# A change to a kernel

A Trainium2 kernel in raw Bass. Each change is traced through the code before it is run; then its result is given, and at the end why.

## The kernel

This version passes the check below. Parts that the changes do not touch are left out, as marked.

~~~python
from contextlib import ExitStack
import concourse.bass as bass
from concourse import mybir
ALU = mybir.AluOpType
ACT = mybir.ActivationFunctionType
AX_X = mybir.AxisListType.X
F32 = mybir.dt.float32
F32R = mybir.dt.float32r
BF16 = mybir.dt.bfloat16
F16 = mybir.dt.float16
U8 = mybir.dt.uint8
I16 = mybir.dt.int16
I32 = mybir.dt.int32
P = 128
EPS = 1e-5
ACT_LEVELS = 15.0
WGT_LEVELS = 7.0
BELOW_ONE = 1.0 - 2.0**-24
S_SCALE, S_WA, S_AA, S_AA2 = range(4)
C_RSC, C_RWA, C_RAA, C_RAA2, C_QIN, C_SUP0, C_SUP, C_OUT0, C_OUT, C_W, C_IQ, C_IQ2, C_NEG = range(13)
W_MEAN, W_D, W_SQ, W_ND, W_VAR, W_ROOT, W_SCALE, W_BIAS = range(8)
LOW_SUM = -32768.0
SPARSE = (9, 11, 13, 15)
LISTS = 8
PICKED = 48
def gnn_kernel(nc, x, adj, adj_t, adj_u, adj_g, weight, pairs, wq_t, bq, wk_t, bk, is_pair, sup_d, at_d, out):
    N, D = x.shape
    T = N // P
    KD = D // P
    GT = 4
    G = T // GT
    CHUNK = T * P
    PIECE = CHUNK // 4
    NE = pairs.shape[0]
    EP = next(p for p in range(P, 0, -1) if NE % p == 0)
    EC = NE // EP
    HEADS = 8
    DK = D // HEADS
    EARLY = 2
    AHEAD = 8
    SLOTS = 4
    WARM_SUMS, WARM_FIRST, WARM_T = 16, 4, (18, 0)
    RAW = 5
    PARTS = 2
    RING = 4
    S = len(SPARSE)
    BLOCKS = LISTS * PICKED // P
    SPAN = N // LISTS
    HALF = CHUNK // 2
    dense_late = [t for t in range(GT, T) if t not in SPARSE]
    ND = GT + len(dense_late)
    WIDE = 2
    POOL_LO = [0] + list(range(10, 4 * (GT + 1)))
    VECTOR_LO = [p for p in range(4 * (GT + 1)) if p not in POOL_LO]
    ctx = ExitStack()
    with ctx:
        def sb(name, shape, dt):
            return ctx.enter_context(nc.sbuf_tensor(name, shape, dt))
        def ps(name, shape, dt):
            return ctx.enter_context(nc.psum_tensor(name, shape, dt))
        def align(at):
            return (at + 31) // 32 * 32
        def over(name, shape, dt, at):
            return nc.alloc_sbuf_tensor_at(name, shape, dt, offset=at)
        def sem(name):
            return ctx.enter_context(nc.semaphore(name))
        x_sb = sb("x_sb", [P, T, D], F32)
        sup_at = align(nc.sbuf_base)
        sup = sb("sup", [P, T, D], F32R)
        raw_at = align(nc.sbuf_base)
        raw = sb("raw", [P, RAW + 2, CHUNK], F32)
# ... lines 72 to 74 left out
        wide = sb("wide", [P, WIDE, BLOCKS * D], F32R)
# ... lines 76 to 80 left out
        w_q_at = align(nc.sbuf_base)
# ... lines 82 to 112 left out
        nb = sb("nb", [P, T], F32)
        junk = over("junk", [P, CHUNK], U8, w_i_at)
        early_junk = ring[:, 2, :]
        narrow = over("narrow", [P, S, BLOCKS * D], F16, w_q_at)
        rest = over("rest", [P, S, (BLOCKS + 1) * P], F32R, raw_at + (RAW + 1) * CHUNK * 4)
        high = over("high", [P, 2, (BLOCKS + 1) * P], F16, w_i_at + CHUNK)
        members = over("members", [P, SPAN], F32, w_at)
        found = over("found", [P, PICKED], F32, w_at + 4 * SPAN)
# ... lines 121 to 143 left out
        psT_i = [acc[4][:, :].bitcast(I16)[:, 0:D], acc[5][:, :].bitcast(I16)[:, 0:D]]
        first_ln = [(0, 1), (1, 1)] + [(t, 2) for t in range(2, T, 2)]
        second_ln = [(0, GT)] + [(t, 1) for t in range(GT, T)]
        second_roots = [(0, GT), (4, 4), (8, 2), (10, 2)] + [(t, 1) for t in range(12, T)]
        FIRST = len(first_ln)
        x_loads = [(0, 1), (1, 1), (2, 2)] + [(g * GT, GT) for g in range(1, G)]
        x_in = [sem(f"x_in{n}") for n in range(len(x_loads))]
# ... lines 151 to 171 left out
        wide_ready = sem("wide_ready")
# ... lines 173 to 256 left out
        def ws(i):
            return w_sm[:, i:i + 1]
        def wait_h(eng, j):
            if j < EARLY:
                eng.wait_ge(hq_ready, j + 1)
            else:
                eng.wait_ge(h_ready, j - EARLY + 1)
        def wait_hT(eng, j):
            if j == 0:
                eng.wait_ge(hqT_ready, 1)
            else:
                eng.wait_ge(hqT_bounded, j)
        def wait_lo_piece(eng, p):
            if p in POOL_LO:
                eng.wait_ge(lo_by_pool, POOL_LO.index(p) + 1)
            else:
                eng.wait_ge(lo_piece, VECTOR_LO.index(p) + 1)
        def wait_hi(eng, k):
            if k <= GT:
                eng.wait_ge(hi_piece, 4 * (k + 1))
            else:
                eng.wait_ge(hi_ready, k - GT)
        def wait_lo(eng, k):
            if k <= GT:
                for p in range(4 * k, 4 * k + 4):
                    wait_lo_piece(eng, p)
            else:
                eng.wait_ge(lo_ready, k - GT)
        def base_at(i):
            return base[:, 1 + S + i:2 + S + i]
        def ordinal(t):
            return GT + dense_late.index(t)
        def tile_of(k):
            return k if k < GT else dense_late[k - GT]
        def wait_part_free(eng, k):
            if PARTS <= k < PARTS + GT - 1:
                eng.wait_ge(chunk_used, k - PARTS + 1)
            elif k >= PARTS:
                eng.wait_ge(acc_done, tile_of(k - PARTS) + 1)
        def half_slot(n):
            return n % 4
        def half_place(n):
            b = half_slot(n)
            return raw[:, RAW + b // 2, b % 2 * HALF:(b % 2 + 1) * HALF]
        def picked(n):
            return raw[:, RAW, n * (BLOCKS + 1) * P:(n + 1) * (BLOCKS + 1) * P]
        def load_half(eng, n):
            if n >= 4:
                eng.wait_ge(flagged, n - 3)
            cols = slice(n % 2 * HALF, (n % 2 + 1) * HALF)
            eng.dma_start(half_place(n), adj_t[SPARSE[n // 2], :, cols]).then_inc(half_in[half_slot(n)], 16)
        def wait_used(eng, n):
            eng.wait_ge(acc_done, SPARSE[n] + 1)
        halves = [slice(0, D // 2), slice(D // 2, D)]
        last_halves = [(acc[(T - 1) % 8], halves[0]), (acc[(T - 3) % 8], halves[1])]
        def first_no(t):
            return next(n + 1 for n, (a, m) in enumerate(first_ln) if a <= t < a + m)
        def second_no(t):
            return next(n + 1 for n, (a, m) in enumerate(second_ln) if a <= t < a + m)
        def root_no(t):
            return next(n + 1 for n, (a, m) in enumerate(second_roots) if a <= t < a + m)
        block = ctx.enter_context(nc.Block())
        def general(eng):
            eng.wait_ge(flag_ready, 1)
            return eng.If(eng.value_load(flag[0:1, 0:1]) > 0)
        def one_ahead(eng, *sems):
            for s, step in sems:
                eng.sem_inc(s, step)
        @block.sync
        def _(sp):
            def load_x(n):
                a, m = x_loads[n]
                sp.dma_start(x_sb[:, a:a + m, :],
                             x[a * P:(a + m) * P, :].rearrange("(t p) d -> p t d", p=P)).then_inc(x_in[n], 16)
            def load_w(k):
                sp.dma_start(w_sb[:, k, :], weight[k * P:(k + 1) * P, :]).then_inc(w_in[k], 16)
            def load_adj(k):
                if k >= RAW:
                    wait_lo(sp, k - RAW)
                    sp.wait_ge(screened, k - RAW + 1)
                sp.dma_start(raw[:, k % RAW, :], adj_t[tile_of(k)]).then_inc(adj_in[k % RAW], 16)
            def load_own(n):
                t = SPARSE[n]
                sp.wait_ge(flagged, 2 * S)
                sp.dma_start(picked(n)[:, BLOCKS * P:], adj_t[t, :, t * P:(t + 1) * P]).then_inc(own_in[n], 16)
            def store_sup(g):
                sp.wait_ge(sup_h_ready, 4 * g + 4)
                sp.dma_start(sup_d[1 + 4 * g * P:1 + (4 * g + 4) * P, :].rearrange("(i p) d -> p i d", p=P),
                             sup_h[:, 4 * g:4 * g + 4, :]).then_inc(sup_stored, 16)
            def store(t):
                if t < T - 1:
                    sp.wait_ge(out_ready, t + 1)
                else:
                    sp.wait_ge(last_out_ready, 2)
                cols = slice(0, D) if t < T - 1 else halves[1]
                sp.dma_start(out[t * P:(t + 1) * P, cols], ring[:, t % RING, cols]).then_inc(out_stored[t % RING], 16)
# ... lines 353 to 362 left out
            load_adj(GT + 1)
            sp.dma_start(sup_d[0:1, :], sup_h[0:1, 0, :]).then_inc(sup_stored, 16)
            for g in range(3):
                store_sup(g)
            load_adj(GT + 2)
            store_sup(3)
            for n in range(S):
                load_own(n)
            load_adj(GT + 3)
            load_adj(GT + 4)
            for k in range(GT + 5, ND):
                load_adj(k)
            for t in range(T - 1):
                store(t)
            sp.wait_ge(flag_ready, 1)
            met = sp.value_load(flag[0:1, 0:1])
            store(T - 1)
            for b in range(RING):
                sp.wait_ge(out_stored[b], 16 * (T // RING + (b == (T - 1) % RING)))
            with sp.If(met > 0):
# ... lines 383 to 385 left out
                with sp.Fori(0, T) as t:
                    sp.wait_ge(g_x1, t + 1)
                    sp.dma_start(raw[:, 2, :], adj_u[bass.ds(t * P, P), :]).then_inc(g_adj_in, 16)
                sp.dma_start(wqT_sb[:, :, :], wq_t.rearrange("(k p) o -> p k o", p=P)).then_inc(g_weights_in, 16)
                sp.dma_start(wkT_sb[:, :, :], wk_t.rearrange("(k p) o -> p k o", p=P)).then_inc(g_weights_in, 16)
# ... lines 391 to 394 left out
                with sp.Fori(0, T) as t:
                    sp.dma_start(is_pair[bass.ds(t * P, P), :], raw[:, 0, :]).then_inc(g_pairs_zero, 16)
                sp.wait_ge(g_scattered, 16 * EC)
                with sp.Fori(0, T) as t:
                    sp.wait_ge(g_attn_ready, t + 1)
                    sp.dma_start(raw[:, 0, :], is_pair[bass.ds(t * P, P), :]).then_inc(g_rows_in, 16)
                    sp.dma_start(raw[:, 1, :], adj[bass.ds(t * P, P), :]).then_inc(g_rows_in, 16)
                    sp.wait_ge(g_out_ready, t + 2)
                    sp.dma_start(out[bass.ds(t * P, P), :], out_stage).then_inc(g_out_stored, 16)
                sp.wait_ge(g_out_stored, 16 * T + 16)
        @block.scalar
        def _(act):
            def split_piece(p):
                k, q = p // 4, p % 4
                if q == 0:
                    act.wait_ge(adj_in[k % RAW], 16 * (k // RAW + 1))
                    wait_part_free(act, k)
                cols = slice(q * PIECE, (q + 1) * PIECE)
                nc.scalar.activation(hi[:, k % PARTS, cols], raw[:, k % RAW, cols], ACT.Copy,
                                     accum_out=low[:, p:p + 1]).then_inc(hi_piece, 1)
            def split_hi(k):
                act.wait_ge(adj_in[k % RAW], 16 * (k // RAW + 1))
                wait_part_free(act, k)
                at = 4 * (GT + 1) + k - GT - 1
                nc.scalar.activation(hi[:, k % PARTS, :], raw[:, k % RAW, :], ACT.Copy,
                                     accum_out=low[:, at:at + 1]).then_inc(hi_ready, 1)
            def screen_ones(k):
                act.wait_ge(adj_in[k % RAW], 16 * (k // RAW + 1))
                if k:
                    act.wait_ge(screened, k)
                nc.scalar.activation(junk[:, :], raw[:, k % RAW, :], ACT.Relu, bias=below[:, :],
                                     accum_out=screen[:, k:k + 1]).then_inc(screened, 1)
            def relu1(j):
                act.wait_ge(nm_ready, first_no(j))
                nc.scalar.activation(ring[:, j % RING, :], x_sb[:, j, :], ACT.Relu, bias=nm[:, j:j + 1],
                                     scale=cn[:, C_QIN:C_QIN + 1]).then_inc(relu_ready, 1)
            def copy_T(j):
                act.wait_ge(hqT_in_psum, j + 1)
                nc.scalar.activation(h_qT[:, j % 2, :], psT_i[j % 2], ACT.Copy).then_inc(hqT_ready, 1)
            def round_h(j):
                act.wait_ge(nb_ready, first_no(j) - EARLY)
                if j >= SLOTS:
                    act.wait_ge(hqT_in_psum, j - SLOTS + 1)
                nc.scalar.activation(h_i[:, j % SLOTS, :], x_sb[:, j, :], ACT.Identity, bias=nb[:, j:j + 1],
                                     scale=rs[:, j:j + 1]).then_inc(h_ready, 1)
            def relu_sup(j):
                act.wait_ge(sup_in_psum, j + 1)
                if j >= 2:
                    act.wait_ge(sup_ready, j - 1)
                nc.scalar.activation(z_sup[:, j % 2, :], ps_S[j % 2][:, :], ACT.Relu,
                                     scale=cn[:, C_SUP:C_SUP + 1]).then_inc(z_ready, 1)
            def split_high(n):
                act.wait_ge(own_in[n], 16)
                act.wait_ge(rows_in[n], 16 * BLOCKS)
                if n >= 2:
                    wait_used(act, n - 2)
                nc.scalar.activation(high[:, n % 2, :], picked(n), ACT.Copy).then_inc(high_ready, 1)
            def widen(n):
                act.wait_ge(sup_in[n], 16 * BLOCKS)
                if n >= WIDE:
                    wait_used(act, n - WIDE)
                nc.scalar.activation(wide[:, n % WIDE, :], narrow[:, n, :], ACT.Copy).then_inc(wide_ready, 1)
            def store_lists():
                act.wait_ge(found_ready, 2)
                act.dma_start(at_d.rearrange("y (q s) -> q y s", s=PICKED), found_at[0:S * LISTS, :, :]).then_inc(at_out, 16)
            def load_lists():
                act.wait_ge(at_out, 16)
                for y in range(2):
                    act.dma_start(at_sb[:, y, :].rearrange("p (n j) -> p n j", j=BLOCKS),
                                  at_d[y].rearrange("(n p j) -> p n j", n=S, j=BLOCKS)).then_inc(at_in, 16)
            def relu2(t):
                act.wait_ge(var_ready, FIRST - EARLY + second_no(t))
                if t >= RING:
                    act.wait_ge(out_stored[t % RING], 16 * (t // RING))
                nc.scalar.activation(ring[:, t % RING, :], x_sb[:, t, :], ACT.Relu, bias=mv[:, t, 0:1],
                                     scale=-1.0).then_inc(yp_ready, 1)
            def round_w(k):
                nc.scalar.activation(w_i[:, k, :], w_sb[:, k, 0:D], ACT.Identity, bias=ws(W_BIAS),
                                     scale=ws(W_SCALE)).then_inc(w_rounded, 1)
            def sums(t):
                act.wait_ge(x_in[t], 16)
                if t:
                    act.wait_ge(x_squared, t)
                nc.scalar.activation(early_junk, x_sb[:, t, :], ACT.Copy, accum_out=xs[:, t, 0:1]).then_inc(x_summed, 1)
                act.wait_ge(x_mean, t + 1)
                nc.scalar.activation(early_junk, x_sb[:, t, :], ACT.Square, bias=xm[:, t:t + 1],
                                     accum_out=xs[:, t, 1:2]).then_inc(x_squared, 1)
# ... lines 482 to 500 left out
            for j in range(4, T + 2):
                if j <= T:
                    relu_sup(j - 1)
                if j < 8:
                    load_half(act, j - 4)
                elif 11 <= j < 15:
                    load_half(act, j - 7)
                for t in (j + 1, j + 2):
                    if t < T and (t < AHEAD and t == j + 1 or t >= AHEAD and t == j + 2):
                        round_h(t)
                if j < T - 2:
                    split_piece(j)
                elif j <= T:
                    split_piece(2 * j - T + 2)
                    split_piece(2 * j - T + 3)
                if j in (8, 10):
                    k = 3 if j == 8 else GT
                    act.dma_start(raw[:, k, :], adj_t[k]).then_inc(adj_in[k], 16)
                if j == 10:
                    act.wait_ge(const_ready, 3)
# ... lines 521 to 528 left out
            load_lists()
            screen_ones(4)
            screen_ones(5)
            screen_ones(6)
            split_hi(7)
            screen_ones(7)
            screen_ones(8)
            split_hi(8)
            for t in range(GT):
                relu2(t)
            split_high(0)
            widen(0)
            split_hi(ordinal(10))
# ... lines 542 to 546 left out
            split_hi(ordinal(12))
            relu2(6)
            relu2(7)
            relu2(8)
            split_hi(ordinal(14))
            relu2(9)
            split_high(2)
            widen(2)
            screen_ones(10)
            relu2(10)
            relu2(11)
            screen_ones(11)
            split_high(3)
            widen(3)
            relu2(12)
            relu2(13)
            relu2(14)
            act.wait_ge(last_out_ready, 1)
# ... lines 565 to 588 left out
        def _(pool):
# ... lines 590 to 596 left out
            def centre(n, a, m):
                pool.wait_ge(var_ready, n - EARLY)
                nc.gpsimd.tensor_scalar(nm[:, a:a + m], mv[:, a:a + m, 0], -1.0, None, ALU.mult).then_inc(nm_ready, 1)
            def mean_of_sum(t):
                pool.wait_ge(x_summed, t + 1)
                nc.gpsimd.tensor_scalar(xm[:, t:t + 1], xs[:, t, 0:1], -1.0 / D, None, ALU.mult).then_inc(x_mean, 1)
                pool.wait_ge(x_mean, t + 1)
                pool.wait_ge(qin_ready, 1)
                nc.gpsimd.tensor_scalar(nm[:, t:t + 1], xm[:, t:t + 1], cn[:, C_QIN:C_QIN + 1], None, ALU.mult).then_inc(nm_ready, 1)
            def var_of_squares(t):
                pool.wait_ge(x_squared, t + 1)
                nc.gpsimd.tensor_scalar(ve[:, t:t + 1], xs[:, t, 1:2], 1.0 / D, EPS, ALU.mult, ALU.add).then_inc(x_var, 1)
                pool.wait_ge(x_var, t + 1)
            def inverse_root(a, m):
                nc.gpsimd.tensor_tensor(rs[:, a:a + m], ve[:, a:a + m], minus_half[:, 0:m], ALU.pow).then_inc(r_ready, 1)
            def cc(i):
                return cn[:, i:i + 1]
            def scs(i):
                return w_sb[:, 0, D + i:D + i + 1]
            def lo_of_piece(p):
                pool.wait_ge(hi_piece, p + 1)
                k, q = p // 4, p % 4
                cols = slice(q * PIECE, (q + 1) * PIECE)
                nc.gpsimd.tensor_tensor(lo[:, k % PARTS, cols], raw[:, k % RAW, cols], hi[:, k % PARTS, cols],
                                        ALU.subtract).then_inc(lo_by_pool, 1)
            pool.wait_ge(w_in[0], 16)
            nc.gpsimd.tensor_scalar(cc(C_IQ), scs(S_AA), 1.0 / ACT_LEVELS, None, ALU.mult).then_inc(const_part, 1)
            nc.gpsimd.tensor_scalar(cc(C_SUP0), scs(S_AA), 1.0 / WGT_LEVELS, scs(S_WA), ALU.mult,
                                    ALU.mult).then_inc(const_part, 1)
# ... lines 626 to 630 left out
            inverse_root(0, 1)
            nc.gpsimd.tensor_scalar(cc(C_W), cc(C_RWA), WGT_LEVELS, None, ALU.mult).then_inc(consts_ready, 1)
            pool.wait_ge(const_part, 2)
            nc.gpsimd.tensor_tensor(cc(C_SUP), cc(C_SUP0), cc(C_RAA2), ALU.mult).then_inc(consts_ready, 1)
# ... lines 635 to 639 left out
            lo_of_piece(0)
            for n in range(EARLY + 1, FIRST + 1):
                a, m = first_ln[n - 1]
                centre(n, a, m)
                inverse_root(a, m)
                pool.wait_ge(nm_ready, n)
                pool.wait_ge(r_ready, n)
                nc.gpsimd.tensor_tensor(nb[:, a:a + m], nm[:, a:a + m], rs[:, a:a + m], ALU.mult).then_inc(nb_ready, 1)
                if a == 4:
# ... lines 649 to 653 left out
                    for n in range(1, S):
                        nc.gpsimd.tensor_scalar(base[:, 1 + n:2 + n], base[:, 1:2], float(n * LISTS), -float(LISTS * SPAN),
                                                ALU.is_ge, ALU.mult).then_inc(base_ready, 1)
                    nc.gpsimd.tensor_scalar(base_at(0), base[:, 1:2], float(SPAN), None, ALU.mult).then_inc(base_ready, 1)
                if a == 8:
                    nc.gpsimd.iota(node.rearrange("p n (l e) -> p n l e", e=2), pattern=[[0, S], [0, LISTS], [P, 2]], base=1,
                                   channel_multiplier=1, allow_small_or_imprecise_dtypes=True).then_inc(node_part, 1)
                    pool.wait_ge(node_part, 1)
                    for own in range(S):
                        nc.gpsimd.memset(node[:, own, SPARSE[own]:SPARSE[own] + 1], 0.0).then_inc(node_ready, 1)
                if a == 6:
                    for i in range(1, S):
                        pool.wait_ge(base_ready, 1 + S + i)
                        nc.gpsimd.tensor_tensor(base_at(i), base_at(i - 1), base[:, 1 + i:2 + i],
                                                ALU.add).then_inc(base_ready, 1)
            for p in POOL_LO[1:]:
                lo_of_piece(p)
            nc.gpsimd.tensor_tensor(cc(C_OUT0), cc(C_RSC), scs(S_SCALE), ALU.mult).then_inc(const_part, 1)
            pool.wait_ge(const_part, 3)
# ... lines 673 to 676 left out
            def gather_rows(n):
                if n == 0:
                    pool.wait_ge(at_in, 32)
                    pool.wait_ge(flagged, 2 * S)
                for j in range(BLOCKS):
                    nc.gpsimd.indirect_dma_start(
                        picked(n)[:, j * P:(j + 1) * P], None, adj_g,
                        bass.IndirectOffsetOnAxis(ap=at_sb[:, 0, n * BLOCKS + j:n * BLOCKS + j + 1], axis=0),
                    ).then_inc(rows_in[n], 16)
            def gather_sup(n):
                if n == 0:
                    pool.wait_ge(sup_stored, 16 * 5)
                    pool.wait_ge(sup_ready, T)
                for j in range(BLOCKS):
                    nc.gpsimd.indirect_dma_start(
                        narrow[:, n, j * D:(j + 1) * D], None, sup_d,
                        bass.IndirectOffsetOnAxis(ap=at_sb[:, 1, n * BLOCKS + j:n * BLOCKS + j + 1], axis=0),
                    ).then_inc(sup_in[n], 16)
            def second_root(n):
                t, m = second_roots[n]
                pool.wait_ge(var_ready, FIRST - EARLY + second_no(t + m - 1))
                inverse_root(t, m)
            gather_rows(0)
            gather_sup(0)
            second_root(0)
            gather_rows(1)
            gather_sup(1)
            second_root(1)
            gather_rows(2)
            gather_sup(2)
            second_root(2)
            gather_rows(3)
            gather_sup(3)
            for n in range(3, len(second_roots) - 1):
                second_root(n)
            pool.wait_ge(last_var, 1)
            nc.gpsimd.tensor_tensor(rs[:, T - 1:T], mv[:, T - 1, 1:2], minus_half[:, 0:1], ALU.pow).then_inc(r_ready, 1)
            with general(pool):
                pool.wait_ge(first_stored, 1)
                pool.wait_ge(g_var, 1)
                nc.gpsimd.tensor_tensor(rs[:, :], ve[:, :], minus_half[:, :], ALU.pow).then_inc(g_root, 1)
                nc.gpsimd.memset(raw[:, 0, :], 0.0).then_inc(g_zeroed, 1)
                nc.gpsimd.iota(iota[:, :], pattern=[[1, N]], base=0, channel_multiplier=0,
                               allow_small_or_imprecise_dtypes=True).then_inc(g_iota, 1)
# ... lines 721 to 735 left out
        STEPS = 8 + 4 * HEADS - 1
        MASKED = 3e38
        DIAGONAL = 1e-7
# ... lines 739 to 777 left out
                def chain(ins):
                    done[0] += 1
                    ins.then_inc(g_chain, 1)
                    dve.wait_ge(g_chain, t * STEPS + done[0])
# ... lines 782 to 819 left out
        def _(dve):
            done = [0]
            def step(ins):
                done[0] += 1
                ins.then_inc(dve_chain, 1)
                return done[0]
            def chain(ins):
                dve.wait_ge(dve_chain, step(ins))
            def cc(i):
                return cn[:, i:i + 1]
            def scs(i):
                return w_sb[:, 0, D + i:D + i + 1]
            def first_constants():
                dve.wait_ge(w_in[0], 16)
                chain(nc.vector.reciprocal(cn[:, C_RSC:C_RAA2 + 1], w_sb[:, 0, D:D + 4]))
                nc.vector.tensor_scalar(cc(C_QIN), cc(C_RAA), ACT_LEVELS, None, ALU.mult).then_inc(qin_ready, 1)
            def wait_x(t):
                for n, (a, m) in enumerate(x_loads):
                    if a == t:
                        dve.wait_ge(x_in[n], 16)
            def stats(t):
                return nc.vector.bn_stats(st[:, t, :], x_sb[:, t, :])
            def mean_var(after, a, m):
                dve.wait_ge(dve_chain, after)
                for t in range(a, a + m):
                    ins = nc.vector.bn_aggr(mv[:, t, :], st[:, t, :])
                return step(ins)
            def variance(after, a, m):
                dve.wait_ge(dve_chain, after)
                nc.vector.tensor_scalar(ve[:, a:a + m], mv[:, a:a + m, 1], EPS, None, ALU.add).then_inc(var_ready, 1)
            def variance_in_steps(after, a, m):
                dve.wait_ge(dve_chain, after)
                nc.vector.tensor_scalar(ve[:, a:a + m], mv[:, a:a + m, 1], EPS, cc(C_IQ2), ALU.add,
                                        ALU.mult).then_inc(var_ready, 1)
            def normalise(n, last):
                variance_in_steps(mean_var(step(last), *first_ln[n - 1]), *first_ln[n - 1])
            def quantise_h(j):
                dve.wait_ge(relu_ready, j + 1)
                dve.wait_ge(r_ready, first_no(j))
                nc.vector.tensor_scalar(h_i[:, j % SLOTS, :], ring[:, j % RING, :], rs[:, j:j + 1], ACT_LEVELS, ALU.mult,
                                        ALU.min).then_inc(hq_ready, 1)
            def bound_hT(j):
                dve.wait_ge(hqT_in_psum, j + 1)
                if j >= 2:
                    dve.wait_ge(sup_in_psum, j - 1)
                nc.vector.tensor_scalar(h_qT[:, j % 2, :], psT_i[j % 2], 0.0, ACT_LEVELS, ALU.max, ALU.min).then_inc(hqT_bounded, 1)
            def quantise_sup(i):
                dve.wait_ge(z_ready, i + 1)
                nc.vector.tensor_scalar(sup_h[:, i, :], z_sup[:, i % 2, :], ACT_LEVELS, None, ALU.min).then_inc(sup_h_ready, 1)
                nc.vector.tensor_scalar(sup[:, i, :], z_sup[:, i % 2, :], ACT_LEVELS, None, ALU.min).then_inc(sup_ready, 1)
            def lo_of_piece(p):
                k, q = p // 4, p % 4
                dve.wait_ge(hi_piece, p + 1)
                cols = slice(q * PIECE, (q + 1) * PIECE)
                nc.vector.tensor_tensor(lo[:, k % PARTS, cols], raw[:, k % RAW, cols],
                                        hi[:, k % PARTS, cols], ALU.subtract).then_inc(lo_piece, 1)
            def flag_half(n):
                dve.wait_ge(half_in[half_slot(n)], 16 * (n // 4 + 1))
                nc.vector.tensor_reduce(most[:, n // 2, n % 2 * T // 2:(n % 2 + 1) * T // 2],
                                        half_place(n).rearrange("p (k i) -> p k i", i=P), AX_X, ALU.max,
                                        apply_absolute_value=True).then_inc(flagged, 1)
            def list_values():
                dve.wait_ge(node_ready, S)
                dve.wait_ge(flagged, 2 * S)
                nc.vector.scalar_tensor_tensor(
                    value.rearrange("p e (n l) -> p e n l", n=S), most.rearrange("p n (l e) -> p e n l", e=2), 0.0,
                    node.rearrange("p n (l e) -> p e n l", e=2), ALU.is_gt, ALU.mult).then_inc(value_ready, 1)
                nc.vector.tensor_reduce(beyond[:, 0:1], most.rearrange("p n k -> p (n k)"), AX_X,
                                        ALU.max).then_inc(beyond_ready, 1)
            def take_members():
                dve.wait_ge(listed, 1)
                nc.vector.tensor_copy(members[0:S * LISTS, :], psL[0:S * LISTS, :]).then_inc(members_in, 1)
                dve.wait_ge(members_in, 1)
            def find_places():
                rows = slice(0, S * LISTS)
                dve.wait_ge(base_ready, 1 + 2 * S)
                nc.vector.tensor_scalar(found_at[rows, 0, :], found[rows, :], base[rows, 0:1], None,
                                        ALU.add).then_inc(found_ready, 1)
                nc.vector.tensor_scalar(found_at[rows, 1, :], found[rows, :], base_at(S - 1)[rows, :], None,
                                        ALU.add).then_inc(found_ready, 1)
            def find(r):
                rows, cols = slice(0, S * LISTS), slice(8 * r, 8 * r + 8)
                chain(nc.vector.max(found[rows, cols], members[rows, :]))
                if r == PICKED // 8 - 1:
                    find_places()
                chain(nc.vector.match_replace(members[rows, :], found[rows, cols], members[rows, :], 0.0))
                if r == PICKED // 8 - 1:
                    nc.vector.tensor_reduce(beyond[rows, 1:2], members[rows, :], AX_X, ALU.max).then_inc(beyond_ready, 1)
            def split_rest(n):
                dve.wait_ge(high_ready, n + 1)
                nc.vector.tensor_tensor(rest[:, n, :], picked(n), high[:, n % 2, :],
                                        ALU.subtract).then_inc(rest_ready, 1)
            def split_lo(k):
                wait_hi(dve, k)
                nc.vector.tensor_tensor(lo[:, k % PARTS, :], raw[:, k % RAW, :], hi[:, k % PARTS, :],
                                        ALU.subtract).then_inc(lo_ready, 1)
            def result(t):
                dve.wait_ge(yp_ready, t + 1)
                dve.wait_ge(r_ready, FIRST + root_no(t))
                nc.vector.scalar_tensor_tensor(ring[:, t % RING, :], ring[:, t % RING, :], rs[:, t:t + 1], x_sb[:, t, :],
                                               ALU.mult, ALU.subtract).then_inc(out_ready, 1)
            def last_result(t):
                n = FIRST + len(second_roots)
                dve.wait_ge(out_stored[t % RING], 16 * (t // RING))
                relu_at = step(nc.vector.tensor_scalar(ring[:, t % RING, :], x_sb[:, t, :], mv[:, t, 0:1], 0.0,
                                                       ALU.subtract, ALU.max))
                dve.wait_ge(r_ready, n)
                dve.wait_ge(dve_chain, relu_at)
                for cols in halves:
                    nc.vector.scalar_tensor_tensor(ring[:, t % RING, cols], ring[:, t % RING, cols], rs[:, t:t + 1], x_sb[:, t, cols],
                                                   ALU.mult, ALU.add).then_inc(last_out_ready, 1)
            def w_stats(k):
                dve.wait_ge(w_in[k], 16)
                return nc.vector.bn_stats(w_st[:, k, :], w_sb[:, k, 0:D])
            def round_w(k):
                nc.vector.tensor_scalar(w_i[:, k, :], w_sb[:, k, 0:D], ws(W_MEAN), ws(W_SCALE), ALU.subtract,
                                        ALU.mult).then_inc(dve_chain, 1)
                done[0] += 1
                return done[0]
            def clip_w(k):
                nc.vector.tensor_scalar(w_q[:, k, :], w_i[:, k, :], WGT_LEVELS, -WGT_LEVELS, ALU.min,
                                        ALU.max).then_inc(wq_ready, 1)
# ... lines 942 to 966 left out
            W = D * D
# ... lines 968 to 1012 left out
            bound_hT(8)
            quantise_sup(7)
            lo_of_piece(7)
            normalise(first_no(13), stats(13))
            bound_hT(9)
            quantise_sup(8)
            lo_of_piece(8)
            flag_half(0)
            stats(14)
            bound_hT(10)
            quantise_sup(9)
            lo_of_piece(9)
            normalise(first_no(15), stats(15))
            flag_half(1)
            for j in range(11, T + 2):
                if j < T:
                    bound_hT(j)
                if j <= T:
                    quantise_sup(j - 1)
                if j <= T - 1:
                    flag_half(j - 9)
                elif j == T:
                    flag_half(7)
            list_values()
            take_members()
            for r in range(PICKED // 8):
                find(r)
            split_lo(5)
            dve.wait_ge(const_out, 2)
            def residual(a, m=1):
                for t in range(a, a + m):
                    dve.wait_ge(acc_done, t + 1)
                    nc.vector.scalar_tensor_tensor(x_sb[:, t, :], acc[t % 8][:, :], cc(C_NEG), x_sb[:, t, :],
                                                   ALU.mult, ALU.subtract).then_inc(x1_ready, 1)
                for t in range(a, a + m):
                    dve.wait_ge(x1_ready, t + 1)
                    ins = stats(t)
                variance(mean_var(step(ins), a, m), a, m)
            def last_residual(t):
                for n, (bank, cols) in enumerate(last_halves):
                    dve.wait_ge(acc_done, t + n + 1)
                    nc.vector.scalar_tensor_tensor(x_sb[:, t, cols], bank[:, cols], cc(C_OUT), x_sb[:, t, cols],
                                                   ALU.mult, ALU.add).then_inc(x1_ready, 1)
                    dve.wait_ge(x1_ready, t + n + 1)
                    ins = nc.vector.bn_stats(st[:, t + n, :], x_sb[:, t, cols])
                    if n == 0:
                        dve.wait_ge(dve_chain, step(ins))
                        step(nc.vector.tensor_scalar(st[:, t, 2:3], st[:, t, 2:3], float(D) * EPS, None, ALU.add))
                        dve.wait_ge(flag_sum, 1)
                        nc.vector.tensor_copy(flag[:, :], acc[0][:, 0:1]).then_inc(flag_ready, 1)
                dve.wait_ge(dve_chain, step(ins))
                nc.vector.bn_aggr(mv[:, t, :], st[:, t:t + 2, :].rearrange("p h s -> p (h s)")).then_inc(last_var, 1)
            def count_row():
                dve.wait_ge(screened, ND)
                dve.wait_ge(beyond_ready, 3)
                nc.vector.tensor_scalar(beyond[:, 0:1], beyond[:, 0:1], 1.0, None, ALU.is_ge)
                nc.vector.tensor_reduce(ones_row[:, 2:3], low[:, :], AX_X, ALU.min)
                chain(nc.vector.reduce_sum(ones_row[:, 0:1], screen[:, 0:ND], AX_X))
                chain(nc.vector.reduce_sum(ones_row[:, 1:2], beyond[:, :], AX_X))
                chain(nc.vector.tensor_tensor(ones_row[:, 0:1], ones_row[:, 0:1], ones_row[:, 1:2], ALU.add))
                chain(nc.vector.tensor_scalar(ones_row[:, 3:4], ones_row[:, 2:3], LOW_SUM, None, ALU.is_lt))
                nc.vector.scalar_tensor_tensor(ones_row[:, 1:2], ones_row[:, 0:1], 0.0, ones_row[:, 3:4], ALU.is_gt,
                                               ALU.add).then_inc(row_counted, 1)
# ... lines 1076 to 1079 left out
            residual(5)
            split_lo(8)
            residual(6)
            for t in range(GT):
                result(t)
            split_rest(0)
            residual(7)
            split_lo(ordinal(10))
# ... lines 1088 to 1093 left out
            result(6)
            result(7)
            residual(10)
            residual(11)
            result(8)
            split_rest(2)
            split_lo(ordinal(14))
            residual(12)
            residual(13)
            split_rest(3)
            result(9)
            result(10)
            result(11)
            count_row()
            result(12)
            result(13)
            residual(14)
            last_residual(T - 1)
            result(14)
            dve.wait_ge(last_var, 1)
            last_result(T - 1)
# ... lines 1115 to 1117 left out
        def _(pe):
            def transposes(j):
                wait_h(pe, j)
                if j >= 2:
                    wait_hT(pe, j - 2)
                for k in range(KD):
                    ins = nc.tensor.transpose(psT[j % 2][:, k * P:(k + 1) * P],
                                              h_i[:, j % SLOTS, k * P:(k + 1) * P].bitcast(BF16), ident[:, :])
                ins.then_inc(hqT_in_psum, 1)
            def support(j):
                wait_hT(pe, j)
                if j == 0:
                    pe.wait_ge(w_var, 1)
                if j >= 2:
                    pe.wait_ge(z_ready, j - 1)
                for k in range(KD):
                    if j == 0:
                        pe.wait_ge(wq_ready, k + 1)
                    ins = nc.tensor.matmul(ps_S[j % 2][:, :], h_qT[:, j % 2, k * P:(k + 1) * P], w_q[:, k, :],
                                           start=(k == 0), stop=(k == KD - 1))
                ins.then_inc(sup_in_psum, 1)
            def part(ring_of, slot, at):
                return ring_of[:, slot, at * P:(at + 1) * P]
            def aggregate_first(j, rows=range(GT)):
# ... lines 1142 to 1156 left out
            def list_members():
                pe.wait_ge(value_ready, 1)
                pe.wait_ge(hqT_bounded, T - 1)
                for e in range(2):
                    ins = nc.tensor.transpose(psL[0:S * LISTS, e * P:(e + 1) * P], value[:, e, :], ident[:, :])
                ins.then_inc(listed, 1)
            def sum_flags():
                pe.wait_ge(row_counted, 1)
                pe.wait_ge(x1_ready, 9)
                nc.tensor.matmul(acc[0][:, 0:1], ones[:, :], ones_row[:, 1:2], start=True, stop=True).then_inc(flag_sum, 1)
            def aggregate_picked(t):
                n = SPARSE.index(t)
# ... lines 1169 to 1172 left out
                for bank, cols in [(acc[t % 8], slice(0, D))] if t < T - 1 else last_halves:
# ... lines 1174 to 1176 left out
                    nc.tensor.matmul(bank[:, cols], high[:, n % 2, own], sup_h[:, t, cols], start=True, stop=False)
                    pe.wait_ge(sup_in[n], 16 * BLOCKS)
                    for j in range(BLOCKS):
                        nc.tensor.matmul(bank[:, cols], high[:, n % 2, j * P:(j + 1) * P],
                                         narrow[:, n, j * D + cols.start:j * D + cols.stop], start=False, stop=False)
                    pe.wait_ge(rest_ready, n + 1)
                    nc.tensor.matmul(bank[:, cols], rest[:, n, own], sup[:, t, cols], start=False, stop=False)
                    pe.wait_ge(wide_ready, n + 1)
                    for j in range(BLOCKS):
                        ins = nc.tensor.matmul(bank[:, cols], rest[:, n, j * P:(j + 1) * P],
                                               wide[:, n % WIDE, j * D + cols.start:j * D + cols.stop],
                                               start=False, stop=(j == BLOCKS - 1))
                    ins.then_inc(acc_done, 1)
# ... lines 1190 to 1210 left out
            def warm_up(count):
                for _ in range(count):
                    nc.tensor.matmul(acc[0][:, 0:P], ident[:, :], ident[:, :], start=True, stop=True)
            pe.wait_ge(w_sum, 1)
            nc.tensor.matmul(ps_S[0][:, 0:1], ones[:, :], w_half[:, 0:1], start=True, stop=True).then_inc(w_tot, 1)
            warm_up(WARM_SUMS)
            pe.wait_ge(w_sum, 2)
            nc.tensor.matmul(ps_S[1][:, 0:2], ones[:, :], w_mv[:, :], start=True, stop=True).then_inc(w_tot, 1)
            warm_up(WARM_FIRST)
            for j in range(EARLY):
# ... lines 1221 to 1294 left out
def kernel(x, adj, L0_gnn_adj_scaling_factor, L0_gnn_weight, L0_gnn_wgt_alpha, L0_gnn_act_alpha, L0_gnn_act_alpha2,
# ... lines 1296 to 1300 left out
    N, D = x.shape
    T, GT = N // P, 4
# ... lines 1303 to 1310 left out
    arrays = {
# ... lines 1312 to 1316 left out
        "weight": np.concatenate([np.asarray(L0_gnn_weight), np.tile(scalars, (D, 1))], axis=1),
# ... lines 1318 to 1324 left out
    args = [nc.dram_tensor(n, a.shape, mybir.dt.from_np(a.dtype), kind="ExternalInput").ap() for n, a in arrays.items()]
    out = nc.dram_tensor("out", x.shape, F32, kind="ExternalOutput").ap()
    is_pair = nc.dram_tensor("is_pair", (N, N), F32, kind="Internal").ap()
    sup_d = nc.dram_tensor("sup_d", (N + 1, D), F16, kind="Internal").ap()
    at_d = nc.dram_tensor("at_d", (2, len(SPARSE) * LISTS * PICKED), I32, kind="Internal").ap()
# ... lines 1330 to 1333 left out
~~~

## The check

Each version is built for the chip and then run in the instruction-level simulator with its race detector on. The run must end, and the outputs must be finite and agree with the reference within bounds. A version can fail by a data race, a semaphore race, a deadlock, NaN or inf, wrong values, a read of memory that it has not written, or a refusal by the build. The simulator fills memory that was never written with NaN and refuses most reads of bytes that still belong to an earlier tile.

## Change 1, to the kernel above

~~~diff
--- before.py
+++ after.py
@@ -20,7 +20,7 @@
 C_RSC, C_RWA, C_RAA, C_RAA2, C_QIN, C_SUP0, C_SUP, C_OUT0, C_OUT, C_W, C_IQ, C_IQ2, C_NEG = range(13)
 W_MEAN, W_D, W_SQ, W_ND, W_VAR, W_ROOT, W_SCALE, W_BIAS = range(8)
 LOW_SUM = -32768.0
-SPARSE = (9, 11, 13, 15)
+SPARSE = (9, 11, 13, 14, 15)
 LISTS = 8
 PICKED = 48
 def gnn_kernel(nc, x, adj, adj_t, adj_u, adj_g, weight, pairs, wq_t, bq, wk_t, bk, is_pair, sup_d, at_d, out):
@@ -49,8 +49,8 @@
     HALF = CHUNK // 2
     dense_late = [t for t in range(GT, T) if t not in SPARSE]
     ND = GT + len(dense_late)
-    WIDE = 2
-    POOL_LO = [0] + list(range(10, 4 * (GT + 1)))
+    WIDE, TAKEN = 2, 4
+    POOL_LO = [0] + list(range(8, 4 * (GT + 1)))
     VECTOR_LO = [p for p in range(4 * (GT + 1)) if p not in POOL_LO]
     ctx = ExitStack()
     with ctx:
@@ -113,8 +113,8 @@
         nb = sb("nb", [P, T], F32)
         junk = over("junk", [P, CHUNK], U8, w_i_at)
         early_junk = ring[:, 2, :]
-        narrow = over("narrow", [P, S, BLOCKS * D], F16, w_q_at)
-        rest = over("rest", [P, S, (BLOCKS + 1) * P], F32R, raw_at + (RAW + 1) * CHUNK * 4)
+        narrow = over("narrow", [P, TAKEN, BLOCKS * D], F16, w_q_at)
+        rest = over("rest", [P, TAKEN, (BLOCKS + 1) * P], F32R, raw_at + (RAW + 1) * CHUNK * 4)
         high = over("high", [P, 2, (BLOCKS + 1) * P], F16, w_i_at + CHUNK)
         members = over("members", [P, SPAN], F32, w_at)
         found = over("found", [P, PICKED], F32, w_at + 4 * SPAN)
@@ -144,7 +144,7 @@
         psT_i = [acc[4][:, :].bitcast(I16)[:, 0:D], acc[5][:, :].bitcast(I16)[:, 0:D]]
         first_ln = [(0, 1), (1, 1)] + [(t, 2) for t in range(2, T, 2)]
         second_ln = [(0, GT)] + [(t, 1) for t in range(GT, T)]
-        second_roots = [(0, GT), (4, 4), (8, 2), (10, 2)] + [(t, 1) for t in range(12, T)]
+        second_roots = [(0, GT), (4, 3), (7, 1), (8, 2), (10, 2)] + [(t, 1) for t in range(12, T)]
         FIRST = len(first_ln)
         x_loads = [(0, 1), (1, 1), (2, 2)] + [(g * GT, GT) for g in range(1, G)]
         x_in = [sem(f"x_in{n}") for n in range(len(x_loads))]
@@ -299,7 +299,8 @@
             b = half_slot(n)
             return raw[:, RAW + b // 2, b % 2 * HALF:(b % 2 + 1) * HALF]
         def picked(n):
-            return raw[:, RAW, n * (BLOCKS + 1) * P:(n + 1) * (BLOCKS + 1) * P]
+            at = n % TAKEN * (BLOCKS + 1) * P
+            return raw[:, RAW, at:at + (BLOCKS + 1) * P]
         def load_half(eng, n):
             if n >= 4:
                 eng.wait_ge(flagged, n - 3)
@@ -338,6 +339,8 @@
             def load_own(n):
                 t = SPARSE[n]
                 sp.wait_ge(flagged, 2 * S)
+                if n >= TAKEN:
+                    wait_used(sp, n - TAKEN)
                 sp.dma_start(picked(n)[:, BLOCKS * P:], adj_t[t, :, t * P:(t + 1) * P]).then_inc(own_in[n], 16)
             def store_sup(g):
                 sp.wait_ge(sup_h_ready, 4 * g + 4)
@@ -366,13 +369,15 @@
                 store_sup(g)
             load_adj(GT + 2)
             store_sup(3)
-            for n in range(S):
+            for n in range(TAKEN):
                 load_own(n)
             load_adj(GT + 3)
             load_adj(GT + 4)
             for k in range(GT + 5, ND):
                 load_adj(k)
             for t in range(T - 1):
+                if t == 6:
+                    load_own(4)
                 store(t)
             sp.wait_ge(flag_ready, 1)
             met = sp.value_load(flag[0:1, 0:1])
@@ -453,7 +458,7 @@
                 act.wait_ge(sup_in[n], 16 * BLOCKS)
                 if n >= WIDE:
                     wait_used(act, n - WIDE)
-                nc.scalar.activation(wide[:, n % WIDE, :], narrow[:, n, :], ACT.Copy).then_inc(wide_ready, 1)
+                nc.scalar.activation(wide[:, n % WIDE, :], narrow[:, n % TAKEN, :], ACT.Copy).then_inc(wide_ready, 1)
             def store_lists():
                 act.wait_ge(found_ready, 2)
                 act.dma_start(at_d.rearrange("y (q s) -> q y s", s=PICKED), found_at[0:S * LISTS, :, :]).then_inc(at_out, 16)
@@ -503,8 +508,8 @@
                     relu_sup(j - 1)
                 if j < 8:
                     load_half(act, j - 4)
-                elif 11 <= j < 15:
-                    load_half(act, j - 7)
+                elif 10 <= j < 16:
+                    load_half(act, j - 6)
                 for t in (j + 1, j + 2):
                     if t < T and (t < AHEAD and t == j + 1 or t >= AHEAD and t == j + 2):
                         round_h(t)
@@ -513,7 +518,7 @@
                 elif j <= T:
                     split_piece(2 * j - T + 2)
                     split_piece(2 * j - T + 3)
-                if j in (8, 10):
+                if j in (8, 9):
                     k = 3 if j == 8 else GT
                     act.dma_start(raw[:, k, :], adj_t[k]).then_inc(adj_in[k], 16)
                 if j == 10:
@@ -529,13 +534,15 @@
             load_lists()
             screen_ones(4)
             screen_ones(5)
+            split_hi(7)
             screen_ones(6)
-            split_hi(7)
             screen_ones(7)
+            split_hi(8)
+            relu2(0)
+            relu2(1)
+            relu2(2)
+            relu2(3)
             screen_ones(8)
-            split_hi(8)
-            for t in range(GT):
-                relu2(t)
             split_high(0)
             widen(0)
             split_hi(ordinal(10))
@@ -547,17 +554,17 @@
             split_hi(ordinal(12))
             relu2(6)
             relu2(7)
-            relu2(8)
-            split_hi(ordinal(14))
-            relu2(9)
+            screen_ones(10)
             split_high(2)
             widen(2)
-            screen_ones(10)
+            relu2(8)
+            relu2(9)
             relu2(10)
-            relu2(11)
-            screen_ones(11)
             split_high(3)
             widen(3)
+            relu2(11)
+            split_high(4)
+            widen(4)
             relu2(12)
             relu2(13)
             relu2(14)
@@ -640,6 +647,8 @@
             lo_of_piece(0)
             for n in range(EARLY + 1, FIRST + 1):
                 a, m = first_ln[n - 1]
+                if a == 14:
+                    lo_of_piece(POOL_LO[1])
                 centre(n, a, m)
                 inverse_root(a, m)
                 pool.wait_ge(nm_ready, n)
@@ -666,7 +675,7 @@
                         pool.wait_ge(base_ready, 1 + S + i)
                         nc.gpsimd.tensor_tensor(base_at(i), base_at(i - 1), base[:, 1 + i:2 + i],
                                                 ALU.add).then_inc(base_ready, 1)
-            for p in POOL_LO[1:]:
+            for p in POOL_LO[2:]:
                 lo_of_piece(p)
             nc.gpsimd.tensor_tensor(cc(C_OUT0), cc(C_RSC), scs(S_SCALE), ALU.mult).then_inc(const_part, 1)
             pool.wait_ge(const_part, 3)
@@ -678,6 +687,8 @@
                 if n == 0:
                     pool.wait_ge(at_in, 32)
                     pool.wait_ge(flagged, 2 * S)
+                if n >= TAKEN:
+                    wait_used(pool, n - TAKEN)
                 for j in range(BLOCKS):
                     nc.gpsimd.indirect_dma_start(
                         picked(n)[:, j * P:(j + 1) * P], None, adj_g,
@@ -689,25 +700,18 @@
                     pool.wait_ge(sup_ready, T)
                 for j in range(BLOCKS):
                     nc.gpsimd.indirect_dma_start(
-                        narrow[:, n, j * D:(j + 1) * D], None, sup_d,
+                        narrow[:, n % TAKEN, j * D:(j + 1) * D], None, sup_d,
                         bass.IndirectOffsetOnAxis(ap=at_sb[:, 1, n * BLOCKS + j:n * BLOCKS + j + 1], axis=0),
                     ).then_inc(sup_in[n], 16)
             def second_root(n):
                 t, m = second_roots[n]
                 pool.wait_ge(var_ready, FIRST - EARLY + second_no(t + m - 1))
                 inverse_root(t, m)
-            gather_rows(0)
-            gather_sup(0)
-            second_root(0)
-            gather_rows(1)
-            gather_sup(1)
-            second_root(1)
-            gather_rows(2)
-            gather_sup(2)
-            second_root(2)
-            gather_rows(3)
-            gather_sup(3)
-            for n in range(3, len(second_roots) - 1):
+            for n in range(S):
+                gather_rows(n)
+                gather_sup(n)
+                second_root(n)
+            for n in range(S, len(second_roots) - 1):
                 second_root(n)
             pool.wait_ge(last_var, 1)
             nc.gpsimd.tensor_tensor(rs[:, T - 1:T], mv[:, T - 1, 1:2], minus_half[:, 0:1], ALU.pow).then_inc(r_ready, 1)
@@ -907,7 +911,7 @@
                     nc.vector.tensor_reduce(beyond[rows, 1:2], members[rows, :], AX_X, ALU.max).then_inc(beyond_ready, 1)
             def split_rest(n):
                 dve.wait_ge(high_ready, n + 1)
-                nc.vector.tensor_tensor(rest[:, n, :], picked(n), high[:, n % 2, :],
+                nc.vector.tensor_tensor(rest[:, n % TAKEN, :], picked(n), high[:, n % 2, :],
                                         ALU.subtract).then_inc(rest_ready, 1)
             def split_lo(k):
                 wait_hi(dve, k)
@@ -1013,26 +1017,22 @@
             bound_hT(8)
             quantise_sup(7)
             lo_of_piece(7)
+            flag_half(0)
             normalise(first_no(13), stats(13))
             bound_hT(9)
             quantise_sup(8)
-            lo_of_piece(8)
-            flag_half(0)
+            flag_half(1)
             stats(14)
             bound_hT(10)
             quantise_sup(9)
-            lo_of_piece(9)
             normalise(first_no(15), stats(15))
-            flag_half(1)
+            flag_half(2)
             for j in range(11, T + 2):
                 if j < T:
                     bound_hT(j)
                 if j <= T:
                     quantise_sup(j - 1)
-                if j <= T - 1:
-                    flag_half(j - 9)
-                elif j == T:
-                    flag_half(7)
+                flag_half(j - 8)
             list_values()
             take_members()
             for r in range(PICKED // 8):
@@ -1080,8 +1080,10 @@
             residual(5)
             split_lo(8)
             residual(6)
-            for t in range(GT):
-                result(t)
+            result(0)
+            result(1)
+            result(2)
+            result(3)
             split_rest(0)
             residual(7)
             split_lo(ordinal(10))
@@ -1094,21 +1096,21 @@
             result(6)
             result(7)
             residual(10)
+            split_rest(2)
             residual(11)
             result(8)
-            split_rest(2)
-            split_lo(ordinal(14))
+            result(9)
+            split_rest(3)
             residual(12)
+            count_row()
             residual(13)
-            split_rest(3)
-            result(9)
+            split_rest(4)
             result(10)
             result(11)
-            count_row()
+            residual(14)
             result(12)
+            last_residual(T - 1)
             result(13)
-            residual(14)
-            last_residual(T - 1)
             result(14)
             dve.wait_ge(last_var, 1)
             last_result(T - 1)
@@ -1178,12 +1180,12 @@
                     pe.wait_ge(sup_in[n], 16 * BLOCKS)
                     for j in range(BLOCKS):
                         nc.tensor.matmul(bank[:, cols], high[:, n % 2, j * P:(j + 1) * P],
-                                         narrow[:, n, j * D + cols.start:j * D + cols.stop], start=False, stop=False)
+                                         narrow[:, n % TAKEN, j * D + cols.start:j * D + cols.stop], start=False, stop=False)
                     pe.wait_ge(rest_ready, n + 1)
-                    nc.tensor.matmul(bank[:, cols], rest[:, n, own], sup[:, t, cols], start=False, stop=False)
+                    nc.tensor.matmul(bank[:, cols], rest[:, n % TAKEN, own], sup[:, t, cols], start=False, stop=False)
                     pe.wait_ge(wide_ready, n + 1)
                     for j in range(BLOCKS):
-                        ins = nc.tensor.matmul(bank[:, cols], rest[:, n, j * P:(j + 1) * P],
+                        ins = nc.tensor.matmul(bank[:, cols], rest[:, n % TAKEN, j * P:(j + 1) * P],
                                                wide[:, n % WIDE, j * D + cols.start:j * D + cols.stop],
                                                start=False, stop=(j == BLOCKS - 1))
                     ins.then_inc(acc_done, 1)
~~~

### Trace

1. The hunks in order, assuming T=16, CHUNK=2048, BLOCKS=3 and SPAN=256.
- `SPARSE` gains 14: S=5, dense_late is 4-8, 10, 12 and ND falls from 12 to 11. Sizes and per-n semaphores follow S.
- `TAKEN = 4`. `POOL_LO` becomes [0, 8..19], so `VECTOR_LO` is 1..7.
- `narrow` and `rest` get TAKEN slots.
- `second_roots` has nine entries, (4,4) being split into (4,3),(7,1).
- `picked` and `load_own` are taken modulo TAKEN, with `wait_used`.
- SP: `load_own(4)` goes before `store(6)`.
- Scalar: `widen` modulo; ten halves loaded; adj_t[4] loaded at j=9; screens, splits and relu2 reordered; `split_high(4)` and `widen(4)` added; `split_hi(ordinal(14))` and `screen_ones(11)` dropped.
- Pool: piece 8 moved before `centre` at a=14; gather waits; one loop over S for gathers and roots.
- Vector: `split_rest` modulo; flag halves 0..9; pieces 8 and 9 gone; a new tail order.
- PE: `narrow` and `rest` indices modulo TAKEN.

2. Space. `picked(n)` covers 512 words at n%4*512, so it ends at 2048, inside raw row RAW=5. `rest` takes 4*512*4 = 8192 bytes at row 6, exactly that row. `narrow` keeps its former size because TAKEN equals the old S. The S-shaped tensors grow by tens of bytes; their allocations are left out, so no total can be formed.

3. Is the list arithmetic still right for S=5? The wait `1 + S + i` at i=1 is 7. The printed increments are S-1=4 for the comparisons and 1 for `base_at(0)`, so the left-out lines must give 2. The additions bring 4 more, 11 = `1 + 2 * S`, as `find_places` waits. `node_ready` gets 5 from the memsets, against `dve.wait_ge(node_ready, S)`. The lists occupy 40 partitions. `at_d` has 5*8*48=1920 entries per y, which equals n*p*j = 5*128*3.

4. Halves. Loads 0..3 are at j=4..7 and 4..9 at j=10..15; `flag_half(j - 8)` for j=11..17 gives 3..9 after the explicit 0, 1, 2. Total 10 = 2*S. Could scalar and vector block each other?
- At scalar j=10, `load_half(4)` wants flagged>=1. `flag_half(0)` follows `lo_of_piece(7)`, which wants hi_piece 8, made at scalar j=7.
- At j=11 it wants 2. `flag_half(1)` follows `quantise_sup(8)`, which wants z_ready 9 from j=9.
- At j=12 it wants 3. `flag_half(2)` follows `quantise_sup(9)`, fed at j=10.
- At j=15 it wants 6. `flag_half(5)` is in vector trip 13, whose quantise_sup(12) is fed at j=13, and its half was loaded at j=11.
Half 8 reuses place 0 after flagged>=5, that is, after flag_half(4) read it. half_in[0] then reaches 48 = 16*(8//4+1).

5. Pool piece 8 before `centre` at a=14. Its wait is hi_piece>=9, from `split_piece(8)` at scalar j=8. Does scalar reach there without nb for tiles 14 and 15? At j=8 it runs `round_h(10)`, needing first_no(10)-EARLY=5, which an earlier pool trip gives; `round_h(14)` comes at j=12. split_piece(8) itself waits chunk_used>=1, which also frees lo half 0 before hi_piece 9 is raised. The PE lines raising chunk_used are left out, but the same wait stood before.
Pool increments go 0, 8, 9, ..., matching `POOL_LO.index(p) + 1`. Piece 9 now comes after the a=14 trip, which needs `normalise(first_no(15))`; that follows quantise_sup(9), which the old vector piece 9 also followed. No new cycle is visible.

6. Dense tiles. Loads k=9, 10 remain in `range(GT + 5, ND)`. Load 10 wants lo_ready>=1 and screened>=6, and screen_ones(5) precedes. `split_hi(7)` ahead of screen 6 waits for acc_done>=6; `split_hi(8)` waits for >=7. Those tiles need split_lo(5) and (6), the second on a left-out line. No load needs the postponed screens 6..8: the last one wants screened 6. `count_row` waits ND=11, and the calls run 0..10, with 9 on a left-out line.

7. Reuse at n=4, slot 0. Who last reads picked(0)? `split_high(0)` and `split_rest(0)`. `load_own(4)` and `gather_rows(4)` wait acc_done>=SPARSE[0]+1=10, and tile 9's matmuls wait `rest_ready` 1, which follows `high_ready` 1. For narrow slot 0, tile 9 waits `wide_ready` 1, and gather_sup(4) follows the pool wait. For rest slot 0, split_rest(4) waits high_ready 5, and `split_high(4)` waits acc_done>=14. high slot 0 and wide slot 0 were last read for n=2, tile 13, so the same 14 covers them. All three ways of overwriting are ordered.

8. SP order. `load_own(4)` before store(6) holds stores until acc_done 10. Does tile 9 need store(6)? It needs high, wide and rest of n=0, whose scalar calls follow relu2(3). relu2(10) is the first to need store(6). No cycle.

9. The tail, vector against scalar.
- split_rest(2) wants split_high(2), after relu2(7) and screen_ones(10), with acc_done>=10.
- result(8), result(9) want relu2(8), relu2(9), which want stores 4 and 5.
- split_rest(3) wants split_high(3), after relu2(10): store(6), result(6), already issued. It wants acc_done 12.
- residual(13) wants tile 13, needing rest 3 and wide 3, both earlier.
- split_rest(4) wants split_high(4), after relu2(11) (store(7), so result(7)) and acc_done 14.
- residual(14) wants tile 14: high, rest and wide at 4, all given.
- result(12) wants relu2(12) behind `widen(4)`, which wants gather 4; the pool reached that at acc_done 10.
- last_residual wants rest and wide at 5, and flag_sum after the earlier count_row.
Every wait is met by something ahead of it.

10. Roots. Pool does roots 0..4 in the loop, 5..7 after, then the last: nine increments, matching `FIRST + len(second_roots)`. result(7) wants root 3, needing var of tile 7; result(8) wants root 4, needing tile 9's variance, whose residual is on a left-out vector line; result(10) wants root 5, behind gather_rows(4) and residual(11), both earlier than result(10).

11. Screen moves, and adj_t[4] to raw row 4 one trip earlier. What held row 4 before is not printed. The load at j=8 for row 3 is equally unguarded, and by the row 4 load at j=9 relu_sup(8) has waited on nine support results. Left-out lines in `aggregate`, `aggregate_first`, `aggregate_picked` and `kernel` (adj_g layout, PE dispatch of tile 14) cannot be checked.

12. Weighing. No printed line gives a fault. The riskiest access is the gather into picked slot 0 for n=4; `wait_used(pool, n - TAKEN)` closes it through tile 9's wait on `rest_ready`. If tile 14 had too many neighbours for its lists, `beyond` would send it to the general path, still a right result. The forecast is a pass, with doubt left for unprinted sizes and dispatch.

Verdict before the run: it passes the check (chance of passing: 80 in 100).

### Result

The version passed the check. It also gave the right result on a Trainium2 chip.

## Why change 1 passed

A near version deadlocked:

~~~text
DeadlockException: Deadlock detected!
simulate(): machine quiescent with 11 timeline(s) still parked — deadlock:
  Core 0: PE waits for PL, PL waits for DVE, DVE waits for PE.
  The program has branches, so an instruction said to be still to come may never run.
  Core 0: PE is stuck at I-2423 (Matmult, kernel.py:1152): lo_by_pool (Sem184) is 1 and must be >= 2. PL I-745 (TensorTensor, kernel.py:627) would add 1, but comes 4 instructions after I-739, where PL is stuck; 11 more instructions would add to it.
[cut]
~~~

From that version to this one:

~~~diff
--- before.py
+++ after.py
@@ -648,4 +648,6 @@
             for n in range(EARLY + 1, FIRST + 1):
                 a, m = first_ln[n - 1]
+                if a == 14:
+                    lo_of_piece(POOL_LO[1])
                 centre(n, a, m)
                 inverse_root(a, m)
@@ -674,5 +676,5 @@
                         nc.gpsimd.tensor_tensor(base_at(i), base_at(i - 1), base[:, 1 + i:2 + i],
                                                 ALU.add).then_inc(base_ready, 1)
-            for p in POOL_LO[1:]:
+            for p in POOL_LO[2:]:
                 lo_of_piece(p)
             nc.gpsimd.tensor_tensor(cc(C_OUT0), cc(C_RSC), scs(S_SCALE), ALU.mult).then_inc(const_part, 1)
~~~

The place that could most easily break is piece 8 of the low parts. `POOL_LO` now holds [0, 8..19], so piece 8 moves from the vector engine to Pool, where it is the second increment of `lo_by_pool`.

In the near version every Pool piece after piece 0 followed the whole `first_ln` loop, through `for p in POOL_LO[1:]:`. The last trip has n=9, a=14, and `centre` waits for `var_ready` 7. The vector engine gives that in `normalise(first_no(15), stats(15))`, after `bound_hT(10)`, which needs later PE work, and `quantise_sup(9)`.

The message shows the ring: PE parked with `lo_by_pool` at 1 needing 2, PL at I-739 short of I-745, and DVE waiting for PE. I-739 is likely the `centre` of a=14; the DVE wait is not named.

`if a == 14:` with `lo_of_piece(POOL_LO[1])` before `centre` breaks it. Piece 8's own wait is hi_piece 9 from scalar trip j=8, whose `round_h(10)` needs nb_ready 5, already given; the last `var_ready` that Pool waits for ahead of it is 6, in the a=12 trip, and the vector engine gives that before `bound_hT(9)`. `POOL_LO[2:]` keeps it from running twice.

In the kernel before the change, the vector engine ran `lo_of_piece(8)` before `bound_hT(10)`, so Pool was not in this path. The rule comes from the code and the message: each engine issues in program order, so a piece PE needs must not stand behind a wait that PE's later work must satisfy.

The trace in hindsight. The forecast was right. Step 5 came nearest: it asked whether scalar reaches `split_piece(8)` without nb for tiles 14 and 15, found nb_ready 5 enough, and saw no new cycle in the early placement. It did not ask why the placement was needed: piece 8 left behind `centre` at a=14 would have closed the ring of PE, Pool and the vector engine, and step 12 named the gather into picked slot 0 as riskiest instead. Steps 3, 5, 10 and 11 rested in part on left-out lines (the first base increments, `chunk_used`, the residual of tile 9, the earlier holder of raw row 4). The pass settles those doubts for the simulator, and the right result was also seen on a chip.

To carry over. When a piece of work moves to another engine's queue, list the waits that stand before it there and check whether any needs later work of the engine that consumes the piece.
